# A change to a kernel

A Trainium2 kernel in raw Bass. Each change is traced through the code before it is run; then its result is given, and at the end why.

## The inputs

From the reference program:

~~~python
kernel_name = 'mk_xattn_ffn_d2_seqx_r4_8f97bb'
~~~

The reference program's inputs, by name, type and shape:

~~~text
x: float32 [32, 128, 256]
ctx_1024: float32 [32, 128, 256]
itok_BxS2_0_31: int32 [32, 128]
mask_BxS2_ff1: float32 [32, 128]
L0_xattn_Wq: float32 [256, 256]
L0_xattn_bq: float32 [256]
L0_xattn_Wk: float32 [256, 256]
L0_xattn_bk: float32 [256]
L0_xattn_Wv: float32 [256, 256]
L0_xattn_bv: float32 [256]
L0_xattn_Wo: float32 [256, 256]
L0_xattn_bo: float32 [256]
L0_ffn_router_w: float32 [8, 256]
L0_ffn_w1: float32 [8, 1024, 256]
L0_ffn_w2: float32 [8, 256, 1024]
L0_ffn_expert_scale: float32 [8]
L1_xattn_Wq_c: float32 [256, 256]
L1_xattn_bq_c: float32 [256]
L1_xattn_Wk_s: float32 [256, 256]
L1_xattn_bk_s: float32 [256]
L1_xattn_Wv_s: float32 [256, 256]
L1_xattn_bv_s: float32 [256]
L1_xattn_Wq_s: float32 [256, 256]
L1_xattn_bq_s: float32 [256]
L1_xattn_Wk_c: float32 [256, 256]
L1_xattn_bk_c: float32 [256]
L1_xattn_Wv_c: float32 [256, 256]
L1_xattn_bv_c: float32 [256]
L1_xattn_Wg: float32 [256, 512]
L1_xattn_bg: float32 [256]
L1_ffn_Wg: float32 [256, 8]
L1_ffn_bg: float32 [8]
L1_ffn_W1: float32 [8, 256, 1024]
L1_ffn_W2: float32 [8, 256, 1024]
L1_ffn_W3: float32 [8, 1024, 256]
~~~

## The kernel

This version passes the check below. Parts that the changes do not touch are left out, as marked.

~~~python
from contextlib import ExitStack
import concourse.bass as bass
import concourse.mybir as mybir
ALU = mybir.AluOpType
ACT = mybir.ActivationFunctionType
AX = mybir.AxisListType
F32, F16, I32, U32 = mybir.dt.float32, mybir.dt.float16, mybir.dt.int32, mybir.dt.uint32
P = 128
NB = 32
D = 256
DC = D // P
HEADS, HD = 16, 16
GH = 4
NG = HEADS // GH
E = 8
F = 1024
FC = F // P
T = NB * P
# ... lines 19 to 25 left out
CAP = int(T / E * 1.25)
SPARE1 = E * CAP
CBLK = CAP // P
# ... lines 29 to 34 left out
def build(nc, a, out):
    with ExitStack() as ctx:
# ... lines 37 to 52 left out
        def sem(name):
            s = nc.alloc_semaphore(name=name)
            owned.append(s)
            return s
        psem = sem
        dram = lambda name, shape: nc.dram_tensor("dram_" + name, shape, F32, kind="Internal").ap()
        def dram_ids(name, n, k):
            return nc.dram_tensor("dram_" + name, (n, k), I32, kind="Internal").ap()
        xs = [dram(f"normed{l}", (T + 1, D)) for l in range(2)]
# ... lines 62 to 107 left out
        s_const = sem("const_loaded")
        s_tick = sem("pool_tick")
        def tile(t, b):
            return t[b * P:(b + 1) * P, :] if isinstance(b, int) else t[bass.ds(b * P, P), :]
        def row(t, b):
            return (t[b:b + 1, :] if isinstance(b, int) else t[bass.ds(b, 1), :]).to_broadcast([P, t.shape[1]])
        def chunk(t, b):
            t = t[b:b + 1] if isinstance(b, int) else t[bass.ds(b, 1)]
            return t.rearrange("a p f -> (a p) f")
        def ctx_tile(b):
            t = a["ctxT"][b:b + 1] if isinstance(b, int) else a["ctxT"][bass.ds(b, 1)]
            return t.rearrange("a p c t -> (a p) c t")
        def at_col(t, b):
            return t[:, b:b + 1] if isinstance(b, int) else t[:, bass.ds(b, 1)]
        def piece(t, b, part):
            o = b * (2 * F) + part * F
            return t[:, o:o + F] if isinstance(o, int) else t[:, bass.ds(o, F)]
        def due(v):
            return not isinstance(v, int) or v > 0
        def take(eng, v):
            if not isinstance(v, int):
                eng.sem_inc(s_tick, 1)
        def over(eng, n, body, first=2, tail=2):
            last = first + (n - tail - first) // 2 * 2
            for b in range(first):
                body(b, b % 2)
            with eng.Fori(0, (last - first) // 2, 1) as i:
                body(i * 2 + first, 0)
                body(i * 2 + first + 1, 1)
            for b in range(last, n):
                body(b, b % 2)
# ... lines 139 to 146 left out
        def route_sems(l):
            return {"name": f"r{l}"} | {k: (sem if k in ("rt_scat0", "rt_scat1", "rt_xs0", "rt_xs1") else psem)(f"{k}_{l}") for k in (
# ... lines 149 to 181 left out
        def at1(t, b):
            if isinstance(b, int):
                return t[:, b, :]
            return t[:, bass.ds(b, 1), :].rearrange("p a d -> p (a d)")
# ... lines 186 to 310 left out
        def sp_route_store(r, l, b, p):
            nc.sync.wait_ge(r["rt_xn"], b + 1)
            take(nc.sync, b + 1)
            nc.sync.dma_start(tile(xs[l], b), xn2[:, p, :]).then_inc(r[f"rt_xs{p}"], 16)
        def pool_route_scatter(r, l, b, p, bound):
# ... lines 316 to 321 left out
            for k in range(2):
                pool.indirect_dma_start(ids[l], bass.IndirectOffsetOnAxis(ap=sidx[:, p, k:k + 1], axis=0),
                                        sid[:, p, :] if l == 0 else sidw[:, p, k, :], None, bounds_check=bound, oob_is_err=False).then_inc(r[f"rt_scat{p}"], 16)
        def load_sems(name):
            return [sem(f"{name}_p{i}") for i in range(2)]
        def loads(b, p, m=1):
            return 16 * m + (b - p) * 8 * m
# ... lines 329 to 333 left out
        a_left, a_cleared = sem("a_left"), sem("a_cleared")
        scat = [sem(f"a_scat{i}") for i in range(4)]
        kept = len(owned)
        def first_attention():
# ... lines 338 to 380 left out
            kv_const, q_const, a_const = sem("kv_const"), sem("q_const"), sem("a_const")
            made, ident_ready, fill_ready, sel_steps, sel_ready, qb_ready = (psem(n) for n in (
                "made", "ident_ready", "fill_ready", "sel_steps", "sel_ready", "qb_ready"))
            row_ld, rowf_ready, rowt_done, col_ready = sem("row_ld"), psem("rowf_ready"), psem("rowt_done"), psem("col_ready")
            x_ld, ctx_ld, mask_ld = [sem(f"x_ld{i}") for i in range(4)], load_sems("ctx_ld"), load_sems("mask_ld")
            x1_st, xs_st, stage_ld = load_sems("x1_st"), load_sems("xs_st"), load_sems("stage_ld")
            stage_hi, stage_lo = psem("stage_hi"), psem("stage_lo")
            n1_steps, n1_stat, n1_rstd, xn_ready, xt_done, xnT_ready = (psem(n) for n in (
                "n1_steps", "n1_stat", "n1_rstd", "xn_ready", "xt_done", "xnT_ready"))
            n2_steps, n2_stat, n2_rstd, xn2_ready, x2t_done, x2T_ready = (psem(n) for n in (
                "n2_steps", "n2_stat", "n2_rstd", "xn2_ready", "x2t_done", "x2T_ready"))
            q_done, kv_done, q_ready, k_ready, v_ready = (psem(n) for n in ("q_done", "kv_done", "q_ready", "k_ready", "v_ready"))
            mask_steps, mask_ready, neg_steps, neg_ready = (psem(n) for n in ("mask_steps", "mask_ready", "neg_steps", "neg_ready"))
            s_done = [psem(f"s_done{i}") for i in range(NR)]
            st_done = [psem(f"st_done{i}") for i in range(NR)]
            exp_done = [psem(f"exp_done{i}") for i in range(NR)]
            max_steps, m_ready, mt_done, mT_ready, c_ready = (psem(n) for n in ("max_steps", "m_ready", "mt_done", "mT_ready", "c_ready"))
            pv_done = [psem(f"pv_done{i}") for i in range(4)]
            pvT_ready, back_done = psem("pvT_ready"), psem("back_done")
            u_done, comb_steps, att_ready, ot_done, oT_ready = (psem(n) for n in (
                "u_done", "comb_steps", "att_ready", "ot_done", "oT_ready"))
            out_done, res_ready, x1_ready = psem("out_done"), psem("res_ready"), psem("x1_ready")
            lg_done, top_steps, top_done, hot_steps, hot_ready = (psem(n) for n in ("lg_done", "top_steps", "top_done", "hot_steps", "hot_ready"))
            cnt_done, cnt_read, slot_steps, slot_ready = (psem(n) for n in ("cnt_done", "cnt_read", "slot_steps", "slot_ready"))
            d8_ready, e8_ready, prob_ready, sec_ready, w_steps, w_ready = (psem(n) for n in (
# ... lines 406 to 422 left out
            def a_sync(sp):
# ... lines 424 to 435 left out
                def load_rows(g):
                    if 0 <= g < NB // RB:
                        if due(g - 1):
                            sp.wait_ge(mask_ready, RB * (g - 1))
                        for t, d in ((tokr, a["tok"]), (amr, a["amask"])):
                            sp.dma_start(t[:, g % 2, :], d[RB * g:RB * (g + 1), :].rearrange("b p -> (b p)").partition_broadcast(P)).then_inc(mask_ld[g % 2], 16)
# ... lines 442 to 450 left out
                def store_n(b):
                    if inside(b):
                        sp.wait_ge(xn2_ready, b + 1)
                        sp.dma_start(tile(xs[0], b), xn2[:, b % 2, :]).then_inc(xs_st[b % 2], 16)
                load_x(0)
                sp.dma_start(rows_i[:, :], a["tok"]).then_inc(row_ld, 16)
                sp.dma_start(rows_f[:, 1, :], a["amask"]).then_inc(row_ld, 16)
                load_ctx(0)
                load_rows(0)
# ... lines 460 to 463 left out
                for d, at in ((xs[0], T), (xs[1], T)):
# ... lines 465 to 468 left out
                load_rows(1)
                load_ctx(2)
                load_stage(1)
                for b in range(NB + 3):
                    load_x(b + 4)
                    load_ctx(b + 3)
                    if b > 0 and b % RB == 0:
                        load_rows(b // RB + 1)
# ... lines 477 to 485 left out
            def a_pool(pool):
# ... lines 487 to 559 left out
                def scatter(b):
                    if inside(b):
# ... lines 562 to 564 left out
                        for k in range(2):
                            at = 2 * j + k
                            pool.indirect_dma_start(ids[0], bass.IndirectOffsetOnAxis(ap=gsidx[:, g % 4, at:at + 1], axis=0),
                                                    tokens[:, b:b + 1], None, bounds_check=bound, oob_is_err=False).then_inc(scat[g % 4], 16)
# ... lines 569 to 724 left out
            def a_pe(pe):
                pe.wait_ge(ident_ready, 1)
                pe.wait_ge(rowf_ready, 1)
                pe.wait_ge(row_ld, 32)
# ... lines 729 to 907 left out
            def a_dve(dve, tables):
# ... lines 909 to 916 left out
                dve.wait_ge(row_ld, 32)
# ... lines 918 to 1115 left out
        def first_experts():
# ... lines 1117 to 1127 left out
            NX, NT = 6, 4
            gi = sa("gi", [P, NX, 1], I32)
            xg = sa("xg", [P, NX, D])
# ... lines 1131 to 1134 left out
            hT = sa("hT", [P, 2, 2, FC, P], F16)
            ys = sa("ys", [P, 2, D])
            t_steps, t_ready = psem("t_steps"), psem("t_ready")
            g_ld, i_ld = [sem(f"b_gather{i}") for i in range(NX)], [sem(f"b_ids{i}") for i in range(NX)]
            xT_ld = [sem(f"b_xT{i}") for i in range(NT)]
            hT_ld, y_st = load_sems("b_hT"), load_sems("b_store")
            xhi_ready, xlo_ready, up_done, silu_done, hi_done, lo_done, down_done, y_ready = (psem(f"b_{n}") for n in (
# ... lines 1142 to 1146 left out
            def b_pool(pool, clear, scaled):
                def load_ids(j):
                    if inside(j):
                        if due(j - NX + 1):
                            pool.wait_ge(g_ld[j % NX], nth(j - NX, NX))
                        pool.indirect_dma_start(gi[:, j % NX, :], None, ids[0], bass.IndirectOffsetOnAxis(ap=ypos[:, j:j + 1], axis=0)
                                                ).then_inc(i_ld[j % NX], 16)
                def gather(j):
                    if inside(j):
                        if due(j - NX + 1):
                            pool.wait_ge(xlo_ready, j - NX + 1)
                        pool.wait_ge(i_ld[j % NX], nth(j, NX))
                        pool.indirect_dma_start(xg[:, j % NX, :], None, xs[0], bass.IndirectOffsetOnAxis(ap=gi[:, j % NX, :], axis=0)
                                                ).then_inc(g_ld[j % NX], 16)
# ... lines 1161 to 1164 left out
                for j in range(N_B):
                    load_ids(j + 2)
                    gather(j)
# ... lines 1168 to 1231 left out
            def b_dve(dve):
                def low_x(j):
                    if inside(j):
                        p = j % NT
                        dve.wait_ge(xhi_ready, j + 1)
                        dve.scalar_tensor_tensor(out=x16[:, p, 1, :], in0=xg[:, j % NX, :], scalar=X_SCALE, in1=x16[:, p, 0, :],
# ... lines 1238 to 1247 left out
            def b_act(act, load_weights):
                def high_x(j):
                    if inside(j):
                        p = j % NT
                        act.wait_ge(g_ld[j % NX], nth(j, NX))
                        if due(j - NT + 1):
                            act.wait_ge(xT_ld[p], nth(j - NT, NT))
                        act.activation(x16[:, p, 0, :], xg[:, j % NX, :], ACT.Copy, scale=X_SCALE).then_inc(xhi_ready, 1)
                def silu(j):
                    if inside(j):
# ... lines 1258 to 1260 left out
                        for half in range(2):
                            act.wait_ge(up_done, 2 * j + half + 1)
# ... lines 1263 to 1268 left out
                def y_out(j):
                    if inside(j):
# ... lines 1271 to 1274 left out
                        act.activation(ys[:, p, :], psum[:, 6 + p, 0:D], ACT.Copy, scale=1.0 / (H_SCALE * W_SCALE)).then_inc(y_ready, 1)
# ... lines 1276 to 1281 left out
            def b_pe(pe):
                pe.wait_ge(t_ready, 1)
                expert = {}
                def weights(e, c, part, at, n):
                    return arena[:, bass.ds(e * (CH0 * 2 * F) + (c * 2 + part) * F + at, n)]
                def up(j):
                    if inside(j):
# ... lines 1289 to 1293 left out
                        for half in range(2):
# ... lines 1295 to 1298 left out
                            i.then_inc(up_done, 1)
                def down(j):
                    if inside(j):
# ... lines 1302 to 1304 left out
                        if due(j - 1):
                            pe.wait_ge(y_ready, j - 1)
                        terms = [(c, a_, b_) for c in range(FC) for a_, b_ in ((0, 0), (0, 1), (1, 0))]
# ... lines 1308 to 1314 left out
            def b_sync(sp, first_rows):
                def transpose_x(j):
                    if inside(j):
                        p = j % NT
                        sp.wait_ge(xlo_ready, j + 1)
                        if due(j - NT + 1):
                            sp.wait_ge(up_done, 2 * (j - NT + 1))
# ... lines 1322 to 1331 left out
                def store(j):
                    if inside(j):
                        sp.wait_ge(y_ready, j + 1)
# ... lines 1335 to 1344 left out
        def second_attention():
# ... lines 1346 to 1357 left out
            gi = se("gi", [P, 2, 2], U32)
# ... lines 1359 to 1372 left out
            c_const, c_cast = sem("c_const"), psem("c_cast")
            c_idx, g0_ld, x_ld, xres_ld, ctx_ld = psem("c_idx"), load_sems("c_gather"), load_sems("c_x"), load_sems("c_xres"), load_sems("c_ctx")
            x2_st, x3_st = load_sems("x2_st"), load_sems("x3_st")
            x2_steps, x2_ready, n1_steps, n1_stat, n1_rstd, xn_ready, xt_done, xnT_ready = (psem(f"c_{n}") for n in (
                "x2s", "x2", "n1s", "n1stat", "n1rstd", "xn", "xt", "xnT"))
            ctx_done, row_done, ctx_out, row_out, v_ready = (psem(f"c_{n}") for n in ("ctxp", "rowp", "ctxo", "rowo", "v"))
            s_done, m_steps, m_ready, e_done, p_steps, p_ready, tp_done, pT_ready = (psem(f"c_{n}") for n in (
                "s", "ms", "m", "e", "ps", "p", "tp", "pT"))
            pv_done, both_ready, gate_done, th_ready, r_steps, r_ready, back_done, x3_ready = (psem(f"c_{n}") for n in (
                "pv", "both", "gate", "th", "rs", "r", "back", "x3"))
            SC = D ** -0.5
            def inside(b):
                return not isinstance(b, int) or 0 <= b < NB
# ... lines 1386 to 1417 left out
            def c_sync(sp, first_weights):
# ... lines 1419 to 1423 left out
                def load_x2(b, p):
                    if inside(b):
                        sp.wait_ge(x2_st[p], loads(b, p))
                        take(sp, loads(b, p))
# ... lines 1428 to 1439 left out
                def body(b, p):
                    load_x1(sp, b + 3, 1 - p)
                    load_ctx(sp, b + 2, p)
                    store_x2(b + 2, p)
                    load_x2(b, p)
                    if inside(b - 2):
                        sp_route_store(r, 1, b - 2, p)
                    store(b - 1, 1 - p)
# ... lines 1448 to 1450 left out
                over(sp, NB, body, tail=3)
# ... lines 1452 to 1455 left out
                for p in range(2):
                    sp.wait_ge(x2_st[p], loads(NB - 2 + p, p))
                    sp.wait_ge(x3_st[p], loads(NB - 2 + p, p))
                    sp.wait_ge(r[f"rt_xs{p}"], loads(NB - 2 + p, p))
                    sp.wait_ge(r[f"rt_scat{p}"], 16 * NB)
            def c_pool(pool):
                bound = pool.to_reg(SPARE1 - 1)
                def gather(b, p):
                    if inside(b):
                        if due(2 * (b - p) * 8):
                            pool.wait_ge(g0_ld[p], 2 * (b - p) * 8)
                            take(pool, 2 * (b - p) * 8)
                        nc.gpsimd.tensor_copy(gi[:, p, :], at1(slots, b)).then_inc(c_idx, 1)
                        if due(b - 1):
                            pool.wait_ge(x2_ready, b - 1)
                            take(pool, b - 1)
                        pool.wait_ge(c_idx, b + 1)
                        take(pool, b + 1)
                        for k in range(2):
                            pool.indirect_dma_start(yg[:, p, k, :], None, ys_d, bass.IndirectOffsetOnAxis(ap=gi[:, p, k:k + 1], axis=0)
                                                    ).then_inc(g0_ld[p], 16)
# ... lines 1477 to 1490 left out
                def body(b, p):
                    if inside(b - 2):
                        pool_route_norm(r, b - 2, p)
                    if inside(b - 3):
                        pool_route_scatter(r, 1, b - 3, 1 - p, bound)
                    norm1(b + 2, p)
                    gather(b + 3, 1 - p)
                gather(0, 0)
                gather(1, 1)
                norm1(0, 0)
                gather(2, 0)
                norm1(1, 1)
                over(pool, NB, body, first=4, tail=3)
# ... lines 1504 to 1508 left out
                for p in range(2):
                    pool.wait_ge(r[f"rt_scat{p}"], 16 * NB)
                    pool.wait_ge(r[f"rt_xs{p}"], loads(NB - 2 + p, p))
                    pool.wait_ge(x3_st[p], loads(NB - 2 + p, p))
            def c_act(act):
# ... lines 1514 to 1562 left out
                def body(b, p):
                    expo(b)
                    if inside(b - 2):
                        act_route_norm(r, b - 2, p)
                    ctx_heads(b + 1, 1 - p)
                    gate(b - 1, 1 - p)
                    if inside(b - 2):
                        act_route_transpose(r, b - 2, p)
                    pT_out(b)
                    if inside(b - 2):
                        act_route_exp(r, b - 2)
                    normalise_x(b + 2, p)
                    row_heads(b + 1, 1 - p)
                    xnT_out(b + 2)
                    both_out(b, p)
# ... lines 1578 to 1583 left out
                over(act, NB, body, first=4)
# ... lines 1585 to 1589 left out
            def c_pe(pe):
# ... lines 1591 to 1602 left out
                def from_ctx(b, p):
                    if inside(b):
                        pe.wait_ge(ctx_ld[p], loads(b, p))
# ... lines 1606 to 1656 left out
                def gate(b, p):
                    if inside(b):
                        pe.wait_ge(both_ready, b + 1)
                        pe.wait_ge(xnT_ready, min(b + 3, NB) if isinstance(b, int) else b + 3)
# ... lines 1661 to 1676 left out
                def body(b, p):
                    scores(b, p)
                    from_ctx(b + 1, 1 - p)
                    gate(b - 1, 1 - p)
                    if inside(b - 2):
                        pe.wait_ge(e_done, b + 1)
                        pe_route_transpose(r, b - 2, p)
                    transpose_p(b)
                    if inside(b - 2):
                        logits(b - 2, p)
                    from_rows(b + 1, 1 - p)
                    transpose_x(b + 2, p)
                    if inside(b - 2):
                        pe_route_count(r, b - 2, p)
                    values(b, p)
                    back(b - 1)
# ... lines 1693 to 1696 left out
                over(pe, NB, body, first=4)
# ... lines 1698 to 1705 left out
            def c_dve(dve):
                dve.wait_ge(a_cleared, 1)
                dve.wait_ge(c_const, 16 * NL)
                def add_experts(b, p):
                    if inside(b):
                        dve.wait_ge(g0_ld[p], loads(b, p, 2))
                        dve.wait_ge(x_ld[p], loads(b, p))
# ... lines 1713 to 1743 left out
                    dve.reciprocal(rinv[:, :], rsum[:, :]).then_inc(p_steps, 1)
                    dve.wait_ge(p_steps, k.next())
                    k.end()
                    for d in range(2):
                        i = dve.tensor_scalar(pr[:, d, :], ex[:, d, :], rinv[:, d:d + 1], None, ALU.mult)
                    i.then_inc(p_ready, 1)
                def mix(b, p):
                    if inside(b):
                        dve.wait_ge(th_ready, b + 1)
                        if due(b):
                            dve.wait_ge(back_done, b)
                        k = Steps(2, b)
                        f = lambda t: t.rearrange("p c t -> p (c t)")
                        s2c = f(both[:, p, 1, :, :])
                        dve.tensor_tensor(f(dif[:, :, :]), f(both[:, p, 0, :, :]), s2c, ALU.subtract).then_inc(r_steps, 1)
                        dve.wait_ge(r_steps, k.next())
                        dve.scalar_tensor_tensor(out=f(dif[:, :, :]), in0=f(th[:, p, :, :]), scalar=1.0, in1=f(dif[:, :, :]),
                                                 op0=ALU.add, op1=ALU.mult).then_inc(r_steps, 1)
                        dve.wait_ge(r_steps, k.next())
                        k.end()
                        dve.scalar_tensor_tensor(out=f(res[:, :, :]), in0=f(dif[:, :, :]), scalar=0.5, in1=s2c,
                                                 op0=ALU.mult, op1=ALU.add).then_inc(r_ready, 1)
                def residual(b, p):
                    if inside(b):
                        dve.wait_ge(back_done, b + 1)
                        dve.wait_ge(xres_ld[p], loads(b, p))
                        dve.tensor_tensor(xnew[:, p, :], psum[:, 7, 256:512], xnew[:, p, :], ALU.add).then_inc(x3_ready, 1)
                        dve.wait_ge(x3_ready, b + 1)
                        dve_route_stats(r, b, p)
                def v_out(b, p):
                    if inside(b):
                        dve.wait_ge(row_done, b + 1)
                        dve.tensor_tensor(vs[:, p, :], psum[:, 2, 0:256], bvs[:, :], ALU.add)
                        dve.tensor_tensor(vc[:, p, :], psum[:, 2, 256:512], bvc[:, :], ALU.add).then_inc(v_ready, 1)
                def body(b, p):
                    softmax(b)
                    if inside(b - 3):
                        dve_route_weights(r, 1, b - 3, 1 - p)
                    normalise(b)
                    add_experts(b + 2, p)
                    mix(b - 1, 1 - p)
                    if inside(b - 2):
                        dve_route_top(r, 1, b - 2, p)
                        dve_route_hot(r, 1, b - 2, p)
                    v_out(b + 1, 1 - p)
                    if inside(b - 2):
                        dve_route_slots(r, 1, b - 2, p)
                    residual(b - 1, 1 - p)
                add_experts(0, 0)
                add_experts(1, 1)
                v_out(0, 0)
                over(dve, NB, body, first=4)
                mix(NB - 1, 1)
                for b in (NB - 2, NB - 1):
                    if b == NB - 1:
                        residual(b, 1)
                    dve_route_weights(r, 1, b - 1, 1 - b % 2)
                    dve_route_top(r, 1, b, b % 2)
                    dve_route_hot(r, 1, b, b % 2)
                    dve_route_slots(r, 1, b, b % 2)
                dve_route_weights(r, 1, NB - 1, 1)
            return c_sync, c_pool, c_act, c_pe, c_dve, load_weights, scaled, first_rows
        PIECES = [(at, min(2 * P, CAP - at)) for at in range(0, CAP, 2 * P)]
        NQ = len(PIECES)
        UW = 2 * DC * P + D
        RING = 4
        assert NQ + CBLK == 8 and PIECES[-1][1] == P
        def second_experts():
            work = region(SHARED + 44 * 1024, WEIGHTS - 44 * 1024)
            def sa(name, shape, dt=F32):
                return work("d_" + name, shape, dt)
            slot_ids = sa("slot_ids", [P, E * CBLK, 2], I32)
            gi = sa("gi", [P, E * CBLK], I32)
            xg = sa("xg", [P, 2, CBLK, D])
            xT = sa("xT", [P, 2, 2, DC, CAP], F16)
            wst = sa("wst", [P, 2, UW])
            w16 = sa("w16", [P, RING, 2, UW], F16)
            sg = sa("sg", [P, 2, CAP])
            hf = sa("hf", [P, 2, CAP])
            h16 = sa("h16", [P, 2, 2, CAP], F16)
            rowsum = sa("rowsum", [P, CBLK, D])
            d_ids, d_idx, g_ld, w_ld = load_sems("d_ids"), psem("d_idx"), load_sems("d_gather"), load_sems("d_weights")
            g0_ld = [sem(f"d_gather0_{k}") for k in range(CBLK)]
            row_ld, row_st, d_clear = sem("d_row_load"), sem("d_row_store"), psem("d_clear")
            whi, wlo, tx_done, xhi, xlo = (psem(f"d_{n}") for n in ("whi", "wlo", "tx", "xhi", "xlo"))
            up_done, silu_done, h_ready, hhi, hlo, down_done, y_ready = (psem(f"d_{n}") for n in (
                "up", "silu", "h", "hhi", "hlo", "down", "y"))
            def is_unit(u):
                return not isinstance(u, int) or 0 <= u < E * FC
            def is_expert(e):
                return not isinstance(e, int) or 0 <= e < E
            def slots_of(e):
                return slot_ids[:, e * CBLK:(e + 1) * CBLK, :] if isinstance(e, int) else slot_ids[:, bass.ds(e * CBLK, CBLK), :]
            def load_weights(sp, u, fc):
                if is_unit(u):
                    if due(u - 1):
                        sp.wait_ge(wlo, u - 1)
                        take(sp, u - 1)
                    sp.dma_start(wst[:, fc % 2, :], chunk(a["L1_w"], u)).then_inc(w_ld[fc % 2], 16)
            def first_weights(sp):
                for u in range(2):
                    load_weights(sp, u, u)
            def d_sync(sp):
                for i, (first, last) in enumerate(((0, CBLK), (CBLK, E * CBLK))):
                    sp.dma_start(slot_ids[:, first:last, :], ids[1][first * P:last * P, :].rearrange("(j p) a -> p j a", p=P),
                                 allow_slow_non_contiguous=True).then_inc(d_ids[i], 16)
                def body(e, p):
                    for fc in range(FC):
# ... lines 1852 to 1858 stand in the diff
                pool.wait_ge(d_clear, 1)
                for i, (first, last) in enumerate(((0, CBLK), (CBLK, E * CBLK))):
                    pool.wait_ge(d_ids[i], 16)
                    pool.tensor_copy(gi[:, first:last], slot_ids[:, first:last, 0:1].rearrange("p k a -> p (k a)")).then_inc(d_idx, 1)
                    pool.wait_ge(d_idx, i + 1)
                    if i == 0:
                        for k in range(CBLK):
                            pool.indirect_dma_start(xg[:, 0, k, :], None, xs[1], bass.IndirectOffsetOnAxis(ap=gi[:, k:k + 1], axis=0)).then_inc(g0_ld[k], 16)
# ... lines 1867 to 1901 stand in the diff
                        i = pe.transpose(psum[:, NQ - 1, 2 * P + c * P:2 * P + (c + 1) * P], xg[:, p, k, c * P:(c + 1) * P], ident[:, :])
                    i.then_inc(tx_done, 1)
                def up(e, p, fc, q):
                    u = e * FC + fc
                    at, n = PIECES[q]
                    if q == 0:
                        pe.wait_ge(wlo, u + 1)
                    if fc == 0:
                        pe.wait_ge(xlo, CBLK * e + min(2 * q + 2, CBLK))
                    if due(NQ * (u - 1) + q + 1):
                        pe.wait_ge(h_ready, NQ * (u - 1) + q + 1)
                    for m in range(2):
                        terms = [(c, px, pw) for c in range(DC) for px, pw in ((0, 0), (1, 0), (0, 1))]
                        for k, (c, px, pw) in enumerate(terms):
                            col = (m * DC + c) * P
                            i = pe.matmul(psum[:, q, m * n:(m + 1) * n], w16[:, fc % RING, pw, col:col + P], xT[:, p, px, c, at:at + n],
                                          start=(k == 0), stop=(k == len(terms) - 1))
                    i.then_inc(up_done, 1)
                def down(u, fc, e):
                    if is_unit(u):
                        pe.wait_ge(hlo, u + 1)
                        if fc == 0:
                            if due(e):
                                pe.wait_ge(y_ready, CBLK * e)
                        for k in range(CBLK):
                            for t, (ph_, pw) in enumerate(((0, 0), (0, 1), (1, 0))):
                                i = pe.matmul(psum[:, NQ + k, 0:D], h16[:, fc % 2, ph_, k * P:(k + 1) * P],
                                              w16[:, fc % RING, pw, 2 * DC * P:UW],
                                              start=(fc == 0 and t == 0), stop=(fc == FC - 1 and t == 2))
                        i.then_inc(down_done, 1)
                def body(e, p):
                    for fc in range(FC):
                        for q in range(NQ):
                            if isinstance(e, int) and e == 0 and fc == 0:
                                for k in range(2 * q, min(2 * q + 2, CBLK)):
                                    transpose_x(0, 0, k)
                            if q == NQ - 1 and 1 <= fc <= CBLK and is_expert(e + 1):
                                pe.wait_ge(h_ready, NQ * (e * FC + fc))
                                transpose_x(e + 1, 1 - p, fc - 1)
                            if q == NQ - 1 and 2 <= fc <= CBLK + 1 and is_expert(e + 1):
# ... lines 1942 to 1948 stand in the diff
                    if is_unit(u):
                        act.wait_ge(w_ld[fc % 2], 16 + (u - fc % 2) * 8)
                        if due(u - 3):
                            act.wait_ge(down_done, u - 3)
                        act.activation(w16[:, fc % RING, 0, :], wst[:, fc % 2, :], ACT.Copy, scale=W_SCALE).then_inc(whi, 1)
                def high_x(e, p, k):
                    act.wait_ge(tx_done, CBLK * e + k + 1)
                    act.activation(xT[:, p, 0, :, k * P:(k + 1) * P], psum[:, NQ - 1, 2 * P:4 * P].rearrange("p (c t) -> p c t", c=DC),
                                   ACT.Copy, scale=X_SCALE).then_inc(xhi, 1)
                def silu(u, fc, q):
                    at, n = PIECES[q]
                    act.wait_ge(up_done, NQ * u + q + 1)
                    if due(NQ * (u - 2) + q + 1):
                        act.wait_ge(h_ready, NQ * (u - 2) + q + 1)
                    act.activation(sg[:, fc % 2, at:at + n], psum[:, q, 0:n], ACT.Silu, scale=1.0 / (X_SCALE * W_SCALE)).then_inc(silu_done, 1)
                def high_h(u, fc):
                    act.wait_ge(h_ready, NQ * (u + 1))
                    if due(u - 1):
                        act.wait_ge(down_done, u - 1)
                    act.activation(h16[:, fc % 2, 0, :], hf[:, fc % 2, :], ACT.Copy).then_inc(hhi, 1)
                def body(e, p):
                    for fc in range(FC):
                        u = e * FC + fc
                        for q in range(NQ):
                            if q == NQ - 1 and 1 <= fc <= CBLK and is_expert(e + 1):
                                act.wait_ge(up_done, NQ * (u + 1))
                                high_x(e + 1, 1 - p, fc - 1)
                            silu(u, fc, q)
                        high_w(u + 2, fc + 2)
                        high_h(u, fc)
                high_w(0, 0)
# ... lines 1980 to 1986 stand in the diff
                        dve.wait_ge(whi, u + 1)
                        dve.scalar_tensor_tensor(out=w16[:, fc % RING, 1, :], in0=wst[:, fc % 2, :], scalar=W_SCALE, in1=w16[:, fc % RING, 0, :],
                                                 op0=ALU.mult, op1=ALU.subtract).then_inc(wlo, 1)
                def low_x(e, p, k):
                    dve.wait_ge(xhi, CBLK * e + k + 1)
                    dve.scalar_tensor_tensor(out=xT[:, p, 1, :, k * P:(k + 1) * P],
                                             in0=psum[:, NQ - 1, 2 * P:4 * P].rearrange("p (c t) -> p c t", c=DC),
                                             scalar=X_SCALE, in1=xT[:, p, 0, :, k * P:(k + 1) * P],
                                             op0=ALU.mult, op1=ALU.subtract).then_inc(xlo, 1)
                def hidden(u, fc, q):
                    at, n = PIECES[q]
                    dve.wait_ge(silu_done, NQ * u + q + 1)
                    if due(u - 1):
                        dve.wait_ge(hhi, u - 1)
                    dve.scalar_tensor_tensor(out=hf[:, fc % 2, at:at + n], in0=psum[:, q, n:2 * n], scalar=H_SCALE / (X_SCALE * W_SCALE),
                                             in1=sg[:, fc % 2, at:at + n], op0=ALU.mult, op1=ALU.mult).then_inc(h_ready, 1)
                def low_h(u, fc):
                    dve.wait_ge(hhi, u + 1)
                    dve.tensor_tensor(h16[:, fc % 2, 1, :], hf[:, fc % 2, :], h16[:, fc % 2, 0, :], ALU.subtract).then_inc(hlo, 1)
                def add_rows(e):
                    if is_expert(e):
                        for i in range(2):
                            dve.wait_ge(d_ids[i], 16)
                        dve.wait_ge(row_ld, 16 * CBLK * (e + 1))
                        dve.wait_ge(down_done, FC * (e + 1))
                        take(dve, e + 1)
                        wt = slots_of(e)[:, :, 1:2].bitcast(F32)
                        for k in range(CBLK):
                            dve.scalar_tensor_tensor(out=rowsum[:, k, :], in0=psum[:, NQ + k, 0:D], scalar=wt[:, k, :],
                                                     in1=rowsum[:, k, :], op0=ALU.mult, op1=ALU.add).then_inc(y_ready, 1)
                def body(e, p):
                    for fc in range(FC):
                        u = e * FC + fc
                        for q in range(NQ):
                            hidden(u, fc, q)
                        if 1 <= fc <= CBLK and is_expert(e + 1):
                            low_x(e + 1, 1 - p, fc - 1)
                        low_w(u + 2, fc + 2)
                        low_h(u, fc)
                        if fc == 0:
                            add_rows(e - 1)
                low_w(0, 0)
# ... lines 2029 to 2035 stand in the diff
        a_sems = owned[kept:]
        b_sync, b_pool, b_act, b_pe, b_dve, tables = first_experts()
        for s in a_sems:
            nc.release_semaphore(s)
        c_sync, c_pool, c_act, c_pe, c_dve, c_weights, c_scaled, c_first_rows = second_attention()
        d_sync, d_pool, d_act, d_pe, d_dve, d_first_weights = second_experts()
        with nc.Block() as block:
            @block.sync
            def _(sp):
                a_sync(sp)
                b_sync(sp, c_first_rows)
                c_sync(sp, d_first_weights)
                d_sync(sp)
            @block.gpsimd
            def _(pool):
                a_pool(pool)
                b_pool(pool, a_clear, c_scaled)
                c_pool(pool)
                d_pool(pool)
            @block.scalar
            def _(act):
                a_act(act)
                b_act(act, c_weights)
                c_act(act)
                d_act(act)
            @block.tensor
            def _(pe):
                a_pe(pe)
                b_pe(pe)
                c_pe(pe)
                d_pe(pe)
            @block.vector
            def _(dve):
                a_dve(dve, tables)
                b_dve(dve)
                c_dve(dve)
                d_dve(dve)
def kernel(**inputs):
    import numpy as np
    from concourse import bacc
    from concourse.bass_utils import run_bass_kernel_spmd
    g = {k: np.asarray(v) for k, v in inputs.items()}
    def lhs(w):
        return w.T.reshape(-1, P, w.shape[0]).transpose(1, 0, 2)
    def pcol(v):
        return v.reshape(-1, P).T
    def experts0(w1, w2):
        up = w1.transpose(0, 2, 1).reshape(E, DC, P, F)
        down = w2.transpose(0, 2, 1).reshape(E, FC, P, D).transpose(0, 2, 1, 3)
        down = down.reshape(E, P, 2, F).transpose(0, 2, 1, 3)
        return np.concatenate([up, down], axis=1).reshape(E * CH0, P, F)
    def experts1(w1, w2, w3):
        up = [w.reshape(E, DC, P, FC, P).transpose(0, 3, 2, 1, 4).reshape(E * FC, P, DC * P) for w in (w1, w2)]
        return np.concatenate(up + [w3.reshape(E * FC, P, D)], axis=2)
    arrays = {
        "x": g["x"].reshape(T, D),
        "ctxT": g["ctx_1024"].transpose(0, 2, 1).reshape(NB, DC, P, P).transpose(0, 2, 1, 3),
        "tok": g["itok_BxS2_0_31"], "tokT": g["itok_BxS2_0_31"].reshape(NB, P, 1), "amask": g["mask_BxS2_ff1"],
        "L0_Wq": lhs(g["L0_xattn_Wq"]), "L0_Wk": lhs(g["L0_xattn_Wk"]), "L0_Wv": lhs(g["L0_xattn_Wv"]),
        "L0_Wo": lhs(g["L0_xattn_Wo"]), "L0_bq": pcol(g["L0_xattn_bq"]), "L0_bk": pcol(g["L0_xattn_bk"]),
        "L0_bv": g["L0_xattn_bv"], "L0_bo": g["L0_xattn_bo"],
        "L0_router": lhs(g["L0_ffn_router_w"]), "L0_scale": g["L0_ffn_expert_scale"],
        "L0_w": experts0(g["L0_ffn_w1"], g["L0_ffn_w2"]),
        "L1_bqc": pcol(g["L1_xattn_bq_c"]), "L1_bks": pcol(g["L1_xattn_bk_s"]), "L1_bvs": g["L1_xattn_bv_s"],
        "L1_bqs": pcol(g["L1_xattn_bq_s"]), "L1_bkc": pcol(g["L1_xattn_bk_c"]), "L1_bvc": g["L1_xattn_bv_c"],
        "L1_bg": pcol(g["L1_xattn_bg"]), "L1_Wg": lhs(g["L1_xattn_Wg"]),
        "L1_router": g["L1_ffn_Wg"].reshape(DC, P, E).transpose(1, 0, 2), "L1_ffn_bg": g["L1_ffn_bg"],
        "L1_w": experts1(g["L1_ffn_W1"], g["L1_ffn_W2"], g["L1_ffn_W3"]),
    }
    for n in ("Wq_c", "Wk_s", "Wv_s", "Wq_s", "Wk_c", "Wv_c"):
        arrays[f"L1_{n}"] = lhs(g[f"L1_xattn_{n}"])
    arrays = {f"in_{k}": np.ascontiguousarray(v) for k, v in arrays.items()}
    nc = bacc.Bacc("TRN2", target_bir_lowering=False, num_devices=1)
    aps = {k[3:]: nc.dram_tensor(k, v.shape, mybir.dt.from_np(v.dtype), kind="ExternalInput").ap() for k, v in arrays.items()}
    out = nc.dram_tensor("out", (T, D), F32, kind="ExternalOutput").ap()
    build(nc, aps, out)
    r = run_bass_kernel_spmd(nc, [arrays], core_ids=[0])
    return r.results[0]["out"].reshape(NB, P, D)
~~~

## The check

Each version is built for the chip and then run in the instruction-level simulator with its race detector on. The run must end, and the outputs must be finite and agree with the reference within bounds. A version can fail by a data race, a semaphore race, a deadlock, NaN or inf, wrong values, a read of memory that it has not written, or a refusal by the build. The simulator fills memory that was never written with NaN and refuses most reads of bytes that still belong to an earlier tile.

## Change 1, to the kernel above

~~~diff
--- before.py
+++ after.py
@@ -1852,7 +1852,8 @@
                         load_weights(sp, e * FC + fc + 4, fc)
                 for u in range(2, 4):
                     load_weights(sp, u, u)
-                over(sp, E, body)
+                for e in range(E):
+                    body(e, e % 2)
             def d_pool(pool):
                 last_row = pool.to_reg(T - 1)
                 pool.memset(rowsum[:, :, :], 0.0).then_inc(d_clear, 1)
@@ -1867,35 +1868,37 @@
                 def offsets(e, k):
                     j = e * CBLK + k
                     return bass.IndirectOffsetOnAxis(ap=gi[:, j:j + 1], axis=0)
-                def gather(e, p):
+                def gather(e, k):
                     if is_expert(e):
-                        if due(CBLK * (e - 1)):
-                            pool.wait_ge(tx_done, CBLK * (e - 1))
-                        for k in range(CBLK):
-                            pool.indirect_dma_start(xg[:, p, k, :], None, xs[1], offsets(e, k)).then_inc(g_ld[p], 16)
-                def load_rows(e):
-                    if due(16 * CBLK * e):
+                        if due(e - 1):
+                            pool.wait_ge(tx_done, CBLK * (e - 2) + k + 1)
+                        pool.indirect_dma_start(xg[:, e % 2, k, :], None, xs[1], offsets(e, k)).then_inc(g_ld[e % 2], 16)
+                def load_rows(e, k):
+                    if k == 0 and due(e):
                         pool.wait_ge(row_st, 16 * CBLK * e)
+                    pool.indirect_dma_start(rowsum[:, k, :], None, out, offsets(e, k),
+                                            bounds_check=last_row, oob_is_err=False).then_inc(row_ld, 16)
+                def store_rows(e, k):
+                    pool.wait_ge(y_ready, CBLK * e + k + 1)
+                    pool.indirect_dma_start(out, offsets(e, k), rowsum[:, k, :], None,
+                                            bounds_check=last_row, oob_is_err=False).then_inc(row_st, 16)
+                for k in range(CBLK):
+                    pool.wait_ge(up_done, NQ * max(k - 1, 0) + 1)
+                    gather(1, k)
+                for e in range(E):
                     for k in range(CBLK):
-                        pool.indirect_dma_start(rowsum[:, k, :], None, out, offsets(e, k),
-                                                bounds_check=last_row, oob_is_err=False).then_inc(row_ld, 16)
-                def store_rows(e):
+                        pool.wait_ge(up_done, NQ * (e * FC + k + 3))
+                        load_rows(e, k)
+                        gather(e + 2, k)
                     for k in range(CBLK):
-                        pool.wait_ge(y_ready, CBLK * e + k + 1)
-                        pool.indirect_dma_start(out, offsets(e, k), rowsum[:, k, :], None,
-                                                bounds_check=last_row, oob_is_err=False).then_inc(row_st, 16)
-                gather(1, 1)
-                for e in range(E):
-                    load_rows(e)
-                    gather(e + 2, e % 2)
-                    store_rows(e)
+                        store_rows(e, k)
                 pool.wait_ge(row_st, 16 * CBLK * E)
             def d_pe(pe):
                 def transpose_x(e, p, k):
                     if isinstance(e, int) and e == 0:
                         pe.wait_ge(g0_ld[k], 16)
                     else:
-                        pe.wait_ge(g_ld[p], loads(e - 2 if p == 0 else e, p, CBLK))
+                        pe.wait_ge(g_ld[p], 16 * CBLK * ((e - 2) // 2 if p == 0 else (e - 1) // 2) + 16 * (k + 1))
                     if due(CBLK * e + k):
                         pe.wait_ge(xlo, CBLK * e + k)
                     for c in range(DC):
@@ -1942,7 +1945,8 @@
                                 pe.wait_ge(xlo, CBLK * (e + 1) + fc - 1)
                             up(e, p, fc, q)
                         down(e * FC + fc - 1, (fc - 1) % FC, e)
-                over(pe, E, body)
+                for e in range(E):
+                    body(e, e % 2)
                 down(E * FC - 1, FC - 1, E - 1)
             def d_act(act):
                 def high_w(u, fc):
@@ -1980,7 +1984,8 @@
                 high_w(1, 1)
                 for k in range(CBLK):
                     high_x(0, 0, k)
-                over(act, E, body)
+                for e in range(E):
+                    body(e, e % 2)
             def d_dve(dve):
                 def low_w(u, fc):
                     if is_unit(u):
@@ -2029,7 +2034,8 @@
                 low_w(1, 1)
                 for k in range(CBLK):
                     low_x(0, 0, k)
-                over(dve, E, body)
+                for e in range(E):
+                    body(e, e % 2)
                 add_rows(E - 1)
             return d_sync, d_pool, d_act, d_pe, d_dve, first_weights
         a_sync, a_pool, a_act, a_pe, a_dve, a_clear = first_attention()
~~~

### Trace

1. The diff, in order.
 - d_sync: `over(sp, E, body)` becomes a Python loop over 8 experts; `wst`, `w_ld`, `wlo`.
 - d_pool: `gather(e, p)` becomes `gather(e, k)`, one chunk per call; `xg`, `g_ld`, `tx_done`, `gi`.
 - d_pool: `load_rows(e, k)` and `store_rows(e, k)`, one chunk per call; `rowsum`, `row_ld`, `row_st`, `y_ready`, and DRAM `out`.
 - d_pool: new waits on `up_done` pace the chunks, and loads interleave with gathers.
 - d_pe: the wait on `g_ld[p]` in `transpose_x` now has a threshold per chunk.
 - d_pe, d_act, d_dve: `over` is replaced by full unrolling.

2. Constants: T = 32*128 = 4096 and CAP = 4096/8*1.25 = 640, so CBLK = 5. PIECES are 256, 256, 128, so NQ = 3. FC = 8 and E = 8, which makes 64 units, and `up_done` ends at 192. The builder line `NQ + CBLK == 8` agrees.

3. Unrolled loops. `over` ran bodies 0, 1, then a dynamic loop, then 6, 7, with parity b % 2. The new loop calls body(e, e % 2) for 0..7, the same sequence. `take` only acts on non-integers, so it vanishes, and `s_tick` only loses increments that came with dynamic values. For SP at e=7, fc=4 the unit is 64, and `is_unit` skips it. For e=7, `is_expert(8)` is false. This closes with the same order of work on every engine whose `over` was unrolled.

4. Does any new Pool wait form a cycle? Before the loop, gather(1,k) waits `up_done` at 1, 1, 4, 7, 10. Chunk k of expert 1 is transposed in expert 0 at fc = k+1, q = 2, when PE has issued 3(k+1)+2 ups: 5, 8, 11, 14, 17. Each gather's threshold is below the count reached before its transpose. In the loop, chunk k waits 3(8e+k+3): for e=0, 9, 12, 15, 18, 21; for e=3, 81 to 93; for e=7, 177 to 189, at most 192. Rows of e are used by `add_rows(e)`, which DVE reaches in unit 8(e+1), after its `hidden` calls there. Their loads need at most up 24e+21, which is earlier. `store_rows(e,k)` waits y_ready 5e+k+1, produced by that `add_rows`. PE's next need for gather output is expert e+2 in expert e+1, already issued before the stores. No cycle appears.

5. Is `xg` overwritten too early? gather(2,0) waits tx_done 5*0+0+1 = 1, the transpose of expert 0 chunk 0, the previous reader of xg[:,0,0]. gather(5,2) waits 5*3+3 = 18, which is expert 3 chunk 2. gather(1,k) has `due(0)` false, and slot 1 has had no earlier reader in this phase. `if due(e - 1)` at e=2 is true. Experts 8 and 9 are skipped. The WAR is closed by `tx_done, CBLK * (e - 2) + k + 1`.

6. Rows. `load_rows(e,0)` waits row_st 80e, the full count of all earlier stores, and k=1..4 follow on the same queue after that wait. `rowsum` for e=0 was memset with `d_clear` waited. DVE waits row_ld 80(e+1), the full total of everything issued so far, since loads of e+1 follow stores of e that need y_ready of e. The partial loads therefore have no partial wait. `store_rows` uses y_ready per chunk, raised by DVE in order. These hold.

7. The threshold in `transpose_x`. Before: all 5 gathers of the expert, 80 more per use of the slot. Now: `16 * CBLK * (...) + 16 * (k + 1)`. For e=1: 16, 32, 48, 64, 80. For e=3 on slot 1: 80 + 16(k+1). For e=2: 0 + 16(k+1). The base terms are right, since slot 0's `g_ld[0]` starts with expert 2 and expert 0 uses `g0_ld[k]`.

8. Is a wait for 16(k+1) met only by gathers 0..k? All five gathers of an expert raise one semaphore, `g_ld[e % 2]`. For e=1, gathers 0 and 1 are both released at up_done 1, with no wait on `g_ld` between them. PE waits for 16 after up 5 is issued, when gather 1 may be in flight. The Trainium skill's DMA page says 16 engines finish independently and each posts +1, and that two DMAs in flight sharing one semaphore let "wait sem ≥ 16·(k+1)" pass on the later DMA's early increments. With gather 0 at 15 and gather 1 at 1, the sum is 16 and one engine's rows of chunk 0 are missing.

9. Could the pacing by `up_done` separate the gathers? Gather(1,k+1) for k≥1 is released at 3k+1, while the transpose of chunk k comes after up 3k+5. The next gather is therefore allowed out before the wait for the previous one. `up_done` says nothing about a gather's landing, and no transpose of chunk k lies before that count. For e=2, chunks are released at up 9, 12, 15, 18, 21, and their transposes wait only in expert 1, at fc=1 onward (up 29 and later). All five can be unfinished at the wait for 16.

10. Does queue order on Pool rescue it? The Trainium skill's DMA page says DMAs through the same engine are not ordered in completion and nothing orders the 16 engines. The instruction waits between gathers (`tx_done`, `up_done`, `row_st`, `y_ready`) concern other work. The interleaved `load_rows` raises `row_ld`, which Pool never waits on. Nothing closes the question for the wait for 16. The prologue keeps one semaphore per chunk, `g0_ld[k]`, for exactly these per-chunk waits; the later gathers do not.

11. Weighing. Unrolling, row traffic, slot reuse and liveness hold. The per-chunk wait on shared `g_ld[p]` can be satisfied by increments of a later gather, from transpose_x(1, 1, 0) onward on every expert except 0. The structure is present in every schedule, so a race detector should name it as a wait met by different increments. The unordered read of `xg` is its data-side consequence. Forecast: a semaphore race, first on `d_gather`.

Verdict before the run: it fails with a semaphore race (chance of passing: 7 in 100).

### Result

The version failed with a semaphore race.

~~~text
SemaphoreRace: PE (I-26723) waits for semaphore $157 d_gather_p1 >= 16, which can be met by Pool (I-3580) (incremented it to 16) and also by Pool (I-3584) (incremented it to 32): on hardware the wait may pass after either.
~~~

## Trying a fix

Step 8 found it: PE's I-26723 waits for `$157` d_gather_p1 >= 16, chunk 0 of expert 1; Pool's I-3580 and I-3584 fit gathers 0 and 1, reaching 16 and 32. Each slot and chunk needs its own semaphore; slots must differ, since `gather(2, k)` waits on nothing of expert 1's gathers.

~~~diff
--- before.py
+++ after.py
@@ -1823,6 +1823,7 @@
             h16 = sa("h16", [P, 2, 2, CAP], F16)
             rowsum = sa("rowsum", [P, CBLK, D])
-            d_ids, d_idx, g_ld, w_ld = load_sems("d_ids"), psem("d_idx"), load_sems("d_gather"), load_sems("d_weights")
+            d_ids, d_idx, w_ld = load_sems("d_ids"), psem("d_idx"), load_sems("d_weights")
             g0_ld = [sem(f"d_gather0_{k}") for k in range(CBLK)]
+            g_ld = [g0_ld, [sem(f"d_gather1_{k}") for k in range(CBLK)]]
             row_ld, row_st, d_clear = sem("d_row_load"), sem("d_row_store"), psem("d_clear")
             whi, wlo, tx_done, xhi, xlo = (psem(f"d_{n}") for n in ("whi", "wlo", "tx", "xhi", "xlo"))
@@ -1873,5 +1874,5 @@
                         if due(e - 1):
                             pool.wait_ge(tx_done, CBLK * (e - 2) + k + 1)
-                        pool.indirect_dma_start(xg[:, e % 2, k, :], None, xs[1], offsets(e, k)).then_inc(g_ld[e % 2], 16)
+                        pool.indirect_dma_start(xg[:, e % 2, k, :], None, xs[1], offsets(e, k)).then_inc(g_ld[e % 2][k], 16)
                 def load_rows(e, k):
                     if k == 0 and due(e):
@@ -1896,8 +1897,5 @@
             def d_pe(pe):
                 def transpose_x(e, p, k):
-                    if isinstance(e, int) and e == 0:
-                        pe.wait_ge(g0_ld[k], 16)
-                    else:
-                        pe.wait_ge(g_ld[p], 16 * CBLK * ((e - 2) // 2 if p == 0 else (e - 1) // 2) + 16 * (k + 1))
+                    pe.wait_ge(g_ld[p][k], 16 * (e // 2 + 1))
                     if due(CBLK * e + k):
                         pe.wait_ge(xlo, CBLK * e + k)
~~~

Each of the ten semaphores counts one gather per use of its slot and chunk, so expert e needs `16 * (e // 2 + 1)`. `gather(e + 2, k)` waits for the transpose of expert e's chunk k, which itself follows PE's wait, so no later increment can meet that wait. Seven semaphores become ten; the total beside left-out lines is likely below the 256 on the core, of which some are reserved. Row counts are full totals. The remaining risk is a fault that the race hid. Chance of passing: 88 in 100.

The patched version passed the check.

The run confirms that one semaphore per slot and chunk cures the race; the patched version was not run on a chip. Pacing and per-chunk waits stay; it costs three more semaphores. "`gather(2, k)` waits on nothing of expert 1's gathers" is false: its `up_done` wait, 9 + 3k, follows PE's wait for `gather(1, k)`, after 3k + 5 ups. Five semaphores would likely do, untested. The forecast's total below 256 guessed at left-out lines.

## Why change 1 failed

A wait must not be one that different increments can meet: that is the race detector's rule. Before the change the five gathers shared a semaphore too, but PE waited for the expert's full count, which needs all five. The DMA page of the Trainium skill reports stale partitions on trn2 when two DMAs in flight shared a semaphore, so a chip could transpose rows of `xg` that have not landed (not run).

The trace in hindsight. The verdict was right, by the right cause. Step 8 and the counts of step 9 decided it and hold. Step 9's "`up_done` says nothing about a gather's landing" is too broad: an up that PE issues after its wait for a gather shows that this gather has landed if no other gather's increments can meet that wait in its place, but the up that releases a gather comes before PE's wait for the preceding chunk of the same expert. Step 10 rightly pointed to `g0_ld[k]` as the per-chunk form. Step 11 is a little too broad: the wait for chunk 4 asks for the full count of the expert, so it cannot pass early. The patched version leaves the unrolled loops and the row traffic as the change made them, so its pass supports steps 3, 4 and 6 in the simulator.

To carry over. When a wait for a whole batch of DMAs is split into waits per transfer, check that each partial threshold has its own semaphore, or that each later transfer on the shared one is issued only after that wait has passed or after the transfers that the wait counts have landed.
